# A change to a kernel

A Trainium2 kernel in Tile. Each change is traced through the code before it is run; then its result is given, and at the end why.

## The inputs

The reference program's inputs, by name, type and shape:

~~~text
x: float32 [32, 96, 56, 56]
L0_conv_w1: float32 [576, 96, 1, 1]
L0_conv_g1: float32 [576]
L0_conv_b1: float32 [576]
L0_conv_m1: float32 [576]
L0_conv_v1: float32 [576]
L0_conv_w2: float32 [576, 1, 3, 3]
L0_conv_g2: float32 [576]
L0_conv_b2: float32 [576]
L0_conv_m2: float32 [576]
L0_conv_v2: float32 [576]
L0_conv_se_w1: float32 [24, 576, 1, 1]
L0_conv_se_b1: float32 [24]
L0_conv_se_w2: float32 [576, 24, 1, 1]
L0_conv_se_b2: float32 [576]
L0_conv_w3: float32 [96, 576, 1, 1]
L0_conv_g3: float32 [96]
L0_conv_b3: float32 [96]
L0_conv_m3: float32 [96]
L0_conv_v3: float32 [96]
L1_conv_ln_g: float32 [2, 96]
L1_conv_ln_b: float32 [2, 96]
L1_conv_in_w: float32 [2, 96, 384]
L1_conv_conv_w: float32 [2, 192, 4]
L1_conv_conv_b: float32 [2, 192]
L1_conv_xproj_w: float32 [2, 192, 38]
L1_conv_dt_w: float32 [2, 6, 192]
L1_conv_dt_b: float32 [2, 192]
L1_conv_A_log: float32 [2, 192, 16]
L1_conv_Dp: float32 [2, 192]
L1_conv_out_w: float32 [2, 192, 96]
L1_conv_gp_w: float32 [96, 96]
L1_conv_gp_b: float32 [96]
L1_conv_fus_w: float32 [96, 192]
L1_conv_fus_b: float32 [96]
L1_conv_bn_g: float32 [96]
L1_conv_bn_b: float32 [96]
~~~

## The kernel

This version passes the check below. Parts that the changes do not touch are left out, as marked.

~~~python
import math
from contextlib import ExitStack
import numpy as np
import concourse.bass as bass
import concourse.tile as tile
from concourse import bass_isa, mybir
from concourse._compat import with_exitstack
from concourse.masks import make_identity
F32 = mybir.dt.float32
AF = mybir.ActivationFunctionType
ALU = mybir.AluOpType
AX = mybir.AxisListType
PSUM = bass.MemoryType.PSUM
DRAM = bass.MemoryType.DRAM
EPS = 1e-5
B, C, H, W = 32, 96, 56, 56
L = H * W
HID, RED = 576, 24
NCT = 5
CTP = [128, 128, 128, 128, 64]
NL, NS, DIN, RANK, KC = 2, 16, 192, 6, 4
LC = 784
HB = LC // 2
LP = 512
NQ = L // LC
RB = HB // W
DG = 8
DB, SN = 32, 4
SG = NS // SN
NB = DIN // 64
NT = 2 * NB * SG
TK = 112
NK = LC // TK
ROUND = 12582912.0
PE_TILES = (0, 1)
FOLD = NCT - 1
SEEN = [(ct, r) for ct in PE_TILES for r in range(4)] + [(ct, 0) for ct in range(NCT) if ct not in PE_TILES]
NSEE = len(SEEN)
G1, B1, M1, V1, G2, B2, M2, V2, SEB2, TAP = 0, 1, 2, 3, 4, 5, 6, 7, 8, 9
NHP = TAP + 9
G3, B3, M3, V3, GPB, FUSB, BNG, BNB, LNG, LNB = 0, 1, 2, 3, 4, 5, 6, 7, 8, 10
NCP = 12
@with_exitstack
def conv_mamba_kernel(ctx, tc, a, out):
    nc = tc.nc
    v, s, g, pe, sp = nc.vector, nc.scalar, nc.gpsimd, nc.tensor, nc.sync
    const = ctx.enter_context(tc.tile_pool(name="const", bufs=1))
    dram = ctx.enter_context(tc.tile_pool(name="dram", bufs=1, space=DRAM))
    def halves(ap):
        return ap.rearrange("p (a l) -> p a l", a=2)
    x1d = [out[b] for b in range(B)]
    pred = [dram.tile([C, L], F32, name=f"pred{b}", tag=f"pred{b}") for b in range(B)]
    def load(name, shape):
        t = const.tile(list(shape), F32, name=name, tag=name)
        sp.dma_start(t, a[name])
        return t
    cp = load("cp", [C, NCP])
    epsc = const.tile([128, 1], F32, name="epsc", tag="epsc")
# ... lines 59 to 61 left out
    g2 = const.tile([C, B], F32, name="g2", tag="g2")
    stats = const.tile([C, 2, B * NQ * 2], F32, name="stats", tag="stats")
    pivot = const.tile([C, 1], F32, name="pivot", tag="pivot")
    def bn_fold(pool, gam, bet, mean, var, p, n, name):
        inv = pool.tile([p, n], F32, name=f"inv{name}", tag=f"inv{name}")
        sh = pool.tile([p, n], F32, name=f"sh{name}", tag=f"sh{name}")
        s.activation(inv, var, AF.Sqrt, bias=epsc[:p])
        v.reciprocal(inv, inv)
        v.tensor_mul(inv, inv, gam)
        v.tensor_mul(sh, mean, inv)
        v.tensor_sub(sh, bet, sh)
        return inv, sh
    with ExitStack() as ph:
        wts = ph.enter_context(tc.tile_pool(name="l0w", bufs=1))
        small = ph.enter_context(tc.tile_pool(name="l0s", bufs=2))
        xin = ph.enter_context(tc.tile_pool(name="l0x", bufs=3))
        hp3 = ph.enter_context(tc.tile_pool(name="l0hp", bufs=1))
        hid = ph.enter_context(tc.tile_pool(name="l0h", bufs=13))
        xo = ph.enter_context(tc.tile_pool(name="l0o", bufs=2))
        dps = ph.enter_context(tc.tile_pool(name="l0d", bufs=4, space=PSUM))
        mm = ph.enter_context(tc.tile_pool(name="mm", bufs=2, space=PSUM))
        def banks(name):
            return mm.tile([128, 2, 512], F32, name=name, tag="mm")
        def loadw(name, shape):
            t = wts.tile(list(shape), F32, name=name, tag=name)
            sp.dma_start(t, a[name])
            return t
        def wtile(name, shape):
            return wts.tile(list(shape), F32, name=name, tag=name)
        NPER = 3 + C + RED
# ... lines 92 to 99 left out
        def fake_quant(w, p, shape, name):
            mx = small.tile([p, 1], F32, name=f"mx{name}", tag=f"mx{name}", bufs=1)
            sc = small.tile([p, 1], F32, name=f"sc{name}", tag=f"sc{name}", bufs=1)
            rs = small.tile([p, 1], F32, name=f"rs{name}", tag=f"rs{name}", bufs=1)
            q = small.tile([p, *shape], F32, name=f"q{name}", tag=f"q{name}", bufs=1)
# ... lines 105 to 114 left out
        xs, maps, h2s, pools, se = {}, {}, {}, {}, {}
        def load_x(b):
            if b < B:
                xs[b] = xin.tile([C, L], F32, name=f"x{b}", tag="x")
                sp.dma_start(xs[b], a["x"][b])
# ... lines 120 to 129 left out
        turn = wtile("turn", [128, NSEE, NPER])
# ... lines 131 to 141 left out
        def folded(name, t):
            to = wtile(name, [128, t.shape[-1]])
            for h in range(2):
                sp.dma_start(to[h * 64 : h * 64 + 64], t[:64])
            return to
# ... lines 147 to 158 left out
        diag = wtile("diag", [128, len(PE_TILES), 9, 32])
# ... lines 160 to 162 left out
        NHB = 3
        hpad = []
        for i in range(NHB):
            t = hp3.tile([128, H + 2, W + 2], F32, name=f"hpad{i}", tag=f"hpad{i}")
            v.memset(t, 0.0)
            hpad.append(t)
        hfold = hp3.tile([128, H // 2 + 2, W + 2], F32, name="hfold", tag="hfold")
# ... lines 170 to 210 left out
        def h2(b, ct, half):
            t = h2s[b, ct, half] = hid.tile([128, 4, HB], F32, name=f"h2_{b}_{ct}_{half}", tag="h2")
            return t
        def pooled(b, ct, r, half):
            if b not in pools:
                pools[b] = small.tile([128, 2, NSEE], F32, name=f"pool{b}", tag="pool", bufs=3)
            return pools[b][:, half, SEEN.index((ct, r)) : SEEN.index((ct, r)) + 1]
        def taps_pe(b, ct, half):
# ... lines 219 to 221 left out
            ps = [dps.tile([128, 512], F32, name=f"dw_{b}_{ct}_{half}_{r}", tag="dw") for r in range(4)]
# ... lines 223 to 233 left out
            for r in range(4):
# ... lines 235 to 237 left out
                )
        def taps_dve(b, ct, half, ts):
            if not 0 <= b < B:
                return
# ... lines 242 to 245 left out
            for t in ts:
# ... lines 247 to 252 left out
                else:
                    v.scalar_tensor_tensor(acc, src, tap, acc, ALU.mult, ALU.add)
        def taps_fold(b, ts):
            if not 0 <= b < B:
                return
# ... lines 258 to 267 left out
        def silu_dve(b, ct, half):
            if not 0 <= b < B:
                return
            e = SEEN.index((ct, 0))
            t = h2s[b, ct, half]
            s.activation(t, t, AF.Silu, bias=tsh[:, e], scale=tinv[:, e], accum_out=pooled(b, ct, 0, half))
        def squeeze(b):
            if not 0 <= b < B:
                return
            d = se[b] = {}
            hsum = d["hsum"] = small.tile([128, NSEE], F32, name=f"hsum{b}", tag="hsum")
            pool = pools.pop(b)
            v.tensor_add(hsum[:, : NSEE - 1], pool[:, 0, : NSEE - 1], pool[:, 1, : NSEE - 1])
            v.tensor_copy(hsum[:, NSEE - 1 :], pool[:, 0, NSEE - 1 :])
        def excite1(b):
            if not 0 <= b < B:
                return
            d = se[b]
            p1 = banks(f"se1_{b}")
            for e in range(NSEE):
                pe.matmul(p1[:RED, 0, 0:1], tsew1[:, e, :], d["hsum"][:, e : e + 1], start=e == 0, stop=e == NSEE - 1)
            s1 = d["s1"] = small.tile([RED, 1], F32, name=f"s1_{b}", tag="s1")
            s.activation(s1, p1[:RED, 0, 0:1], AF.Silu, bias=seb1, scale=1.0 / L)
        def excite2(b):
            if not 0 <= b < B:
                return
            d = se[b]
            p2 = banks(f"se2_{b}")
            for e in range(NSEE):
                pe.matmul(p2[:, 0, e : e + 1], tsew2[:, e, :], d["s1"], start=True, stop=True)
            gate = d["gate"] = small.tile([128, NSEE], F32, name=f"gate{b}", tag="gate")
            v.tensor_add(gate, tseb.rearrange("p e o -> p (e o)"), p2[:, 0, :NSEE])
            s.activation(gate, gate, AF.Sigmoid)
        def gated_w3(b):
            if not 0 <= b < B:
                return
            w3s = se[b]["w3s"] = small.tile([128, NSEE, C], F32, name=f"w3s{b}", tag="w3s", bufs=1)
            v.tensor_mul(w3s, tw3, se[b]["gate"].unsqueeze(2).to_broadcast([128, NSEE, C]))
            se[b]["xsum"] = small.tile([C, NQ], F32, name=f"xsum{b}", tag="xsum")
        def project(b, half):
            if not 0 <= b < B:
                return
            w3s = se[b]["w3s"]
            for q in (2 * half, 2 * half + 1):
                ps = banks(f"c3_{b}_{q}")
                for k in range(2):
                    r = 2 * (q - 2 * half) + k
                    for ct in range(NCT):
                        e = SEEN.index((ct, r if ct in PE_TILES else 0))
                        p = slice(half * 64, half * 64 + 64) if ct == FOLD else slice(0, 128)
                        h = h2s[b, ct, 0 if ct == FOLD else half]
                        pe.matmul(ps[:C, k, :HB], w3s[p, e, :], h[p, r, :], start=ct == 0, stop=ct == NCT - 1)
                x1 = se[b]["x1", q] = xo.tile([C, LC], F32, name=f"x1_{b}_{q}", tag="x1")
                s.activation(halves(x1), ps[:C, :, :HB], AF.Identity, bias=sh3, scale=inv3)
                g.tensor_add(x1, x1, xs[b][:, q * LC : (q + 1) * LC])
                sp.dma_start(x1d[b][:, q * LC : (q + 1) * LC], x1)
        def sum_x(b, half):
            if not 0 <= b < B:
                return
            for q in (2 * half, 2 * half + 1):
                v.tensor_reduce(se[b]["xsum"][:, q : q + 1], se[b].pop(("x1", q)), AX.X, ALU.add)
            if half == 1:
                xm = se[b]["xm"] = small.tile([C, 1], F32, name=f"xmean{b}", tag="xmean")
                v.tensor_reduce(xm, se[b]["xsum"], AX.X, ALU.add)
        def global_branch(b):
# ... lines 333 to 337 left out
            gp = small.tile([C, 1], F32, name=f"gp{b}", tag="gp")
# ... lines 339 to 381 left out
    with ExitStack() as ph:
        wts = ph.enter_context(tc.tile_pool(name="l1w", bufs=1))
        dpool = ph.enter_context(tc.tile_pool(name="l1da", bufs=2, space=PSUM))
        cpool = ph.enter_context(tc.tile_pool(name="l1c", bufs=1, space=PSUM))
        ypool = ph.enter_context(tc.tile_pool(name="l1y", bufs=1, space=PSUM))
        pp = ph.enter_context(tc.tile_pool(name="l1p", bufs=2, space=PSUM))
        udram = ph.enter_context(tc.tile_pool(name="l1u", bufs=3, space=DRAM))
        init = ExitStack()
        once = init.enter_context(tc.tile_pool(name="l1i", bufs=1))
        def loadw(name, shape, pool=wts, by=sp):
            t = pool.tile(list(shape), F32, name=name, tag=name)
            by.dma_start(t, a[name])
            return t
        def bank(name):
            return pp.tile([128, 512], F32, name=name, tag="p")
        def wt(shape, tag, bufs, n):
            return work.tile(shape, F32, name=f"{tag}_{n}", tag=tag, bufs=bufs)
        cen = loadw("cen", [C, C])
        mean1 = loadw("mean1", [C, 1])
        inw = loadw("inw", [C, NL, 2 * DIN], once)
        oww = loadw("outw", [C, NL, 2, C], once)
        dpc = loadw("dp", [C, NL, 2, KC + 3], once)
        eye = wts.tile([128, 128], F32, name="eye", tag="eye")
        make_identity(nc, eye)
        rel = wts.tile([128, DB], F32, name="rel", tag="rel")
        v.tensor_reduce(rel, eye.rearrange("p (m s) -> p m s", s=SN), AX.X, ALU.add)
        def pieces():
            for k, c, o, hc, c0 in ((0, 64, 0, 0, 0), (1, DB, 0, 0, 64), (1, DB, DB, 1, 0), (2, 64, 0, 1, DB)):
                for h in range(2):
                    yield slice(h * 64 + o, h * 64 + o + c), k, h, slice(c0, c0 + c), hc
        outw = wts.tile([128, NL, NB, C], F32, name="outw", tag="outwb")
        dp = wts.tile([128, NL, NB, 2], F32, name="dp", tag="dpb")
        for to, k, h, src, hc in pieces():
            sp.dma_start(outw[to, :, k, :], a["outw"][src, :, hc, :])
            s.dma_start(dp[to, :, k, :], a["dp"][src, :, hc, KC + 1 : KC + 3])
        araw = loadw("acol", [128, NL, NT], once, s)
        move = once.tile([128, SG, DG, SN], F32, name="move", tag="move")
        v.tensor_copy(move, eye.rearrange("p (j s d) -> p j d s", j=SG, s=SN))
        acol = wts.tile([128, SG, NL, 2 * NB], F32, name="acol", tag="acolb")
        ps = bank("acol")
        for j in range(SG):
            for m in range(DB // DG):
                pe.matmul(
                    ps[m * 32 : m * 32 + 32, j * NL * 2 * NB : (j + 1) * NL * 2 * NB], move[:, j].rearrange("p d s -> p (d s)"),
                    araw[:, :, m :: DB // DG], start=True, stop=True,
                )
        s.activation(acol, ps[:, : SG * NL * 2 * NB].rearrange("p (j i t) -> p j i t", j=SG, i=NL), AF.Exp)
        v.tensor_scalar(acol, acol, -1.0, None, ALU.mult)
        wz = wts.tile([C + 1, NL, DIN], F32, name="wz", tag="wz")
        wx = wts.tile([C + 1, NL, KC, DIN], F32, name="wx", tag="wx")
        lnb = once.tile([C, NL, C + 1], F32, name="lnb", tag="lnb")
        v.memset(lnb, 0.0)
        inx = once.tile([C + 1, NL, DIN], F32, name="inx", tag="inx")
# ... lines 435 to 455 left out
        wbc = wts.tile([128, NL, NB, 64], F32, name="wbc", tag="wbc")
        g.memset(wbc, 0.0)
        wd = wts.tile([128, NL, NB, 64], F32, name="wd", tag="wd")
        g.memset(wd, 0.0)
        dd = wts.tile([128, NL, NB, 64], F32, name="dd", tag="dd")
        for to, k, h, src, hc in pieces():
# ... lines 462 to 467 left out
        outt = once.tile([C, DIN], F32, name="outt", tag="outt")
# ... lines 469 to 477 left out
        for k in range(NB):
            ps = bank(f"wf_{k}")
            for h in range(2):
                r = slice(h * 64, h * 64 + 64)
                pe.matmul(ps[r, :C], outt[:, k * 64 : k * 64 + 64], fusw[:, 0, :], start=True, stop=True)
            v.tensor_copy(outw[:, NL - 1, k, :], ps[:, :C])
        state = [wts.tile([128, NT], F32, name=f"state{i}", tag=f"state{i}") for i in range(NL)]
        xn = wts.tile([C + 1, KC - 1 + LC], F32, name="xn", tag="xn")
        g.memset(xn[C : C + 1, :], 1.0)
        tails = [wts.tile([C + 1, KC - 1], F32, name=f"tail{i}", tag=f"tail{i}") for i in range(NL)]
        init.close()
        work = ph.enter_context(tc.tile_pool(name="l1", bufs=1))
        MAIN = "natural_log_exp_and_others"
        nch = B * NQ
        TURNS = (range(NK - NK // 2), range(NK - NK // 2, NK))
        units = [(0, 0), (1, 0)]
        for c in range(2, nch):
            units += [(c, 0), (c - 2, 1)]
        units += [(nch - 2, 1), (nch - 1, 1)]
        data = [{} for _ in units]
        seqs = {}
        def through(t, func):
            s.activation(t, t, func)
            s.preload_act_table_set(MAIN)
        both = [slice(h * 64, h * 64 + 64) for h in range(2)]
        def cols(h):
            return slice(h * HB, h * HB + HB)
        def prepare(n):
            c, i = units[n]
            b, q = divmod(c, NQ)
            d = data[n]
            def load():
                if i == 0:
                    seqs[c, 0] = wt([C, LC], "seq0", 3, n)
                    sp.dma_start(seqs[c, 0], x1d[b][:, q * LC : (q + 1) * LC])
            def center(h):
                ps = d["cen", h] = bank(f"cen_{n}_{h}")
                pe.matmul(ps[:C, :HB], cen, seqs[c, i][:, cols(h)], start=True, stop=True)
            def square(h):
                if h == 0:
                    d["sq"] = wt([C, LC], "sq", 1, n)
                s.activation(d["sq"][:, cols(h)], d["cen", h][:C, :HB], AF.Square)
            def variance():
                ps = d["var"] = bank(f"var_{n}")
                for k in range(NK):
                    pe.matmul(ps[:TK, k : k + 1], d["sq"][:, k * TK : (k + 1) * TK], mean1, start=True, stop=True)
            def root():
                va = d["va"] = wt([TK, NK], "va", 1, n)
                rs = d["rs"] = d["var"][:TK, 16 : 16 + NK]
                s.activation(va, d["var"][:TK, :NK], AF.Identity, bias=epsc[:TK])
                s.activation(rs, va, AF.Ln)
                s.activation(rs, rs, AF.Exp, scale=-0.5)
                if q > 0:
                    s.copy(xn[:, : KC - 1], tails[i])
            def newton(step):
                va, rs = d["va"], d["rs"]
                if step == 0:
                    d["nw"] = wt([TK, NK], "nw", 1, n)
                    v.scalar_tensor_tensor(d["nw"], rs, -0.5, va, ALU.mult, ALU.mult)
                if step == 1:
                    v.tensor_mul(d["nw"], d["nw"], rs)
                if step == 2:
                    to = wt([TK, NK], "rs", 1, n)
                    v.scalar_tensor_tensor(to, d["nw"], 1.5, rs, ALU.add, ALU.mult)
                    d["rs"] = to
                    if q == 0:
                        g.memset(xn[:, : KC - 1], 0.0)
            def turn(m):
                ps = d["ct", m] = bank(f"ct_{n}_{m}")
                for k in TURNS[m]:
                    o = (k - TURNS[m][0]) * C
                    pe.matmul(ps[:TK, o : o + C], seqs[c, i][:, k * TK : (k + 1) * TK], cen, start=True, stop=True)
            def normalise(m):
                if m == 0:
                    d["xt"] = wt([TK, NK, C], "xt", 1, n)
                for k in TURNS[m]:
                    o = (k - TURNS[m][0]) * C
                    s.activation(d["xt"][:, k, :], d["ct", m][:TK, o : o + C], AF.Copy, scale=d["rs"][:, k : k + 1])
            def turn_back(h):
                ps = d["xn", h] = bank(f"xn_{n}_{h}")
                for k in range(NK):
                    lo, hi = max(k * TK, h * HB), min((k + 1) * TK, h * HB + HB)
                    if lo < hi:
                        pe.matmul(
                            ps[:C, lo - h * HB : hi - h * HB], d["xt"][:, k, :],
                            eye[:TK, lo - k * TK : hi - k * TK], start=True, stop=True,
                        )
            def normal(h):
                to = xn[:C, KC - 1 + h * HB : KC - 1 + h * HB + HB]
                s.copy(to, d["xn", h][:C, :HB])
            def trail():
                if q + 1 < NQ:
                    s.copy(tails[i], xn[:, LC:])
            def conv(k, taps):
                if taps[0] == 0:
                    d["xs", k] = bank(f"xs_{n}_{k}")
                for o in taps:
                    for h in range(2):
                        pe.matmul(
                            d["xs", k][h * 64 : h * 64 + 64, :HB], wx[:, i, o, k * 64 : k * 64 + 64],
                            xn[:, o + h * HB : o + h * HB + HB], start=o == 0, stop=o == KC - 1,
                        )
            def keep(tag, bufs, ps, k):
                if k == 0:
                    d[tag] = wt([128, NB, HB], tag, bufs, n)
                if tag == "dl":
                    s.activation(d[tag][:, k, :], d[ps, k][:, :HB], AF.Identity, bias=dp[:, i, k, 0:1])
                else:
                    s.copy(d[tag][:, k, :], d[ps, k][:, :HB])
            def gate(k):
                ps = d["zp", k] = bank(f"z_{n}_{k}")
                for h in range(2):
                    pe.matmul(
                        ps[h * 64 : h * 64 + 64, :HB], wz[:, i, k * 64 : k * 64 + 64],
                        xn[:, KC - 1 + h * HB : KC - 1 + h * HB + HB], start=True, stop=True,
                    )
            def project_bc():
                ps = d["bcp"] = bank(f"bc_{n}")
                for k in range(NB):
                    for r in both:
                        pe.matmul(ps[r, :HB], wbc[r, i, k], d["xc"][r, k, :], start=k == 0, stop=k == NB - 1)
            def store_bc():
                bc = d["bcs"] = wt([128, HB], "bcs", 1, n)
                s.copy(bc, d["bcp"][:, :HB])
                d["bc"] = udram.tile([2 * NS, LC], F32, name=f"bcd_{n}", tag="bcd")
                for h in range(2):
                    sp.dma_start(d["bc"][:, cols(h)], bc[h * 64 : h * 64 + 2 * NS, :])
            def project_dt(k):
                ps = d["dtp", k] = bank(f"dt_{n}_{k}")
                for r in both:
                    pe.matmul(ps[r, :HB], wd[r, i, k, :], d["bcs"][r, :], start=True, stop=True)
            def spread(tag, t, ks):
                if tag not in d:
                    d[tag] = udram.tile([DIN, LC], F32, name=f"{tag}d_{n}", tag=f"{tag}d")
                for h in range(2):
                    to = d[tag][:, cols(h)].rearrange("(k m) l -> m k l", k=NB)
                    sp.dma_start(to[:, ks], t[h * 64 : h * 64 + 64, ks])
            def softplus():
                through(d["dl"], AF.Softplus)
                spread("delta", d["dl"], slice(0, NB))
            def bring_x(k):
                d["up", k] = bank(f"up_{n}_{k}")
                s.copy(d["up", k][:, :HB], d["xc"][:, k])
            def input_u(k):
                if k == NB - 1:
                    d["us"] = wt([128, NB, HB], "us", 1, n)
                    g.tensor_mul(d["us"][:, k], d["dl"][:, k], d["xc"][:, k])
                    return
                v.tensor_mul(d["us"][:, k], d["dl"][:, k], d["up", k][:, :HB])
                spread("u", d["us"], slice(0, 1) if k == 0 else slice(1, NB))
            late, then = (9, 4) if n in (3, len(units) - 1) else (0, 0)
            steps = [(-4, load)]
            for h in range(2):
                steps += [(-1 + h + late, lambda h=h: center(h)), (-1 + 1 + h + late, lambda h=h: square(h))]
            steps += [(-1 + 2 + late, variance), (-1 + 3 + late, root), *[(t + late, lambda m=m: newton(m)) for m, t in enumerate((2, 2, 3))]]
            for h in range(2):
                steps += [(7 + h + then, lambda h=h: turn(h)), (8 + h + then, lambda h=h: normalise(h))]
                steps += [(9 + h + then, lambda h=h: turn_back(h)), (10 + h + then, lambda h=h: normal(h))]
            steps += [(11 + 3 + then, trail)]
            for k in range(NB):
                t = (12, 14, 16)[k] + then
                steps += [(t, lambda k=k: conv(k, (0, 1))), (t + 1, lambda k=k: conv(k, (2, 3)))]
                steps += [((14, 16, 18)[k] + then, lambda k=k: keep("xc", 3, "xs", k))]
            steps += [(18.5 + then, lambda: through(d["xc"], AF.Silu)), (20 + then, project_bc), (21 + then, store_bc)]
            for k in range(NB):
                steps += [((17, 19, 21)[k] + then, lambda k=k: gate(k)), ((18, 20, 22)[k] + then, lambda k=k: keep("z", 3, "zp", k))]
                steps += [((22, 22, 23)[k] + then, lambda k=k: project_dt(k)), ((23, 23, 24)[k] + then, lambda k=k: keep("dl", 1, "dtp", k))]
            steps += [(26.5 + then, lambda: through(d["z"], AF.Silu)), (34.5 + then, softplus), (35 + then, lambda: input_u(NB - 1))]
            steps += [(34 + then, lambda: bring_x(0)), (36 + then, lambda: input_u(0))]
            steps += [(38 + then, lambda: bring_x(1)), (39 + then, lambda: input_u(1))]
            return steps
        def finish(n):
            c, i = units[n]
            b, q = divmod(c, NQ)
            d = data[n]
            def project(k):
                if k is None:
                    old = seqs.pop((c, i))
                    through = eye[:C, :C] if i + 1 < NL else fusw[:, 0, :]
                    for h in range(2):
                        d["o", h] = bank(f"o_{n}_{h}")
                        pe.matmul(d["o", h][:C, :HB], through, old[:, cols(h)], start=True, stop=False)
                    return
                for h in range(2):
                    r = slice(h * 64, h * 64 + 64)
                    pe.matmul(d["o", h][:C, :HB], outw[r, i, k, :], d["z"][r, k, :], start=False, stop=k == NB - 1)
            def store(h):
                if i + 1 < NL:
                    if h == 0:
                        seqs[c, i + 1] = wt([C, LC], f"seq{i + 1}", 3, n)
                    s.copy(seqs[c, i + 1][:, cols(h)], d["o", h][:C, :HB])
                    return
                if h == 0:
                    d["pre"] = wt([C, LC], "pre", 1, n)
                at = 2 * c + h
                s.activation(
                    d["pre"][:, cols(h)], d["o", h][:C, :HB], AF.Identity, bias=g2[:, b : b + 1],
                    accum_out=stats[:, 0, at : at + 1],
                )
                if at == 0:
                    s.activation(pivot, stats[:, 0, 0:1], AF.Copy, scale=-1.0 / HB)
                squares = wt([C, HB], "squares", 1, at)
                s.activation(squares, d["pre"][:, cols(h)], AF.Square, bias=pivot, accum_out=stats[:, 1, at : at + 1])
            def count():
                if i + 1 == NL:
                    sp.dma_start(pred[b][:, q * LC : (q + 1) * LC], d["pre"])
                data[n] = {}
            return [
                (4, lambda: [project(k) for k in (None, 0, 1)]), (5, lambda: project(2)),
                (6, lambda: store(0)), (7, lambda: store(1)), (8, count),
            ]
        LAG = 5
        def place(t):
            k, r = divmod(t, 2 * SG)
            return k, r // 2, r % 2
        def fetch(at, tags):
            n, t = divmod(at, NT)
            if not 0 <= n < len(units):
                return
            k, j, p = place(t)
            d = data[n]
            for tag in tags:
                if tag in ("delta", "u"):
                    if j == 0:
                        if p == 0:
                            d[tag, k] = wt([128, 2, LC], f"{tag}b", 2, f"{n}_{t}")
                        to = d[tag, k][:, p, :]
                        c0 = DB * (2 * k + p)
                        sp.dma_start(to, d[tag][c0 : c0 + DB, :].unsqueeze(1).to_broadcast([DB, SN, LC]))
                elif k == 0 and p == 0:
                    to = d[tag, j] = wt([128, LC], tag, 4 if tag == "B" else 5, f"{n}_{t}")
                    c0 = "BC".index(tag) * NS + j * SN
                    sp.dma_start(to, d["bc"][c0 : c0 + SN, :].unsqueeze(0).to_broadcast([DB, SN, LC]))
        das, bxs, hhs, hcs, cps, yps = {}, {}, {}, {}, {}, {}
        def decay(at):
            n, t = divmod(at, NT)
            i, d = units[n][1], data[n]
            k, j, p = place(t)
            das[at] = dpool.tile([128, 2 * 512], F32, name=f"da_{at}", tag="da")
            s.activation(das[at][:, :LC], d["delta", k][:, p, :], AF.Exp, scale=acol[:, j, i, 2 * k + p : 2 * k + p + 1])
        def bring(at):
            n, t = divmod(at, NT)
            k, j, p = place(t)
            if p == 1:
                cps[at] = cpool.tile([128, LP], F32, name=f"cp_{at}", tag="cp")
                s.copy(cps[at], data[n]["C", j][:, :LP])
        def beside(x):
            return x.unsqueeze(1).to_broadcast([128, 2, x.shape[-1]])
        def inject(at):
            n, t = divmod(at, NT)
            k, j, p = place(t)
            if p == 0:
                bx = wt([128, 2, LC], "bx", 3, at)
                g.tensor_mul(bx, data[n]["u", k], beside(data[n]["B", j]))
                for p in range(2):
                    bxs[at + p] = bx[:, p, :]
        def scan(at):
            n, t = divmod(at, NT)
            (c, i), d = units[n], data[n]
            k, j, p = place(t)
            if p == 0:
                hhs[at] = wt([128, 2, LC], "hh", 3, at)
                hcs[at] = wt([128, 2, LC], "hc", 4, at)
            v.tensor_tensor_scan(
                hhs[at - p][:, p, :], das.pop(at)[:, :LC], bxs.pop(at), state[i][:, t : t + 1] if c % NQ else 0.0,
                ALU.mult, ALU.add,
            )
        def product(at):
            if place(at % NT)[2] == 1:
                v.tensor_mul(hcs[at - 1][:, :, :LP], hhs[at - 1][:, :, :LP], beside(cps.pop(at)))
        def rest(at):
            n, t = divmod(at, NT)
            k, j, p = place(t)
            if p == 1:
                g.tensor_mul(hcs[at - 1][:, :, LP:], hhs[at - 1][:, :, LP:], beside(data[n]["C", j][:, LP:]))
        def save(at):
            n, t = divmod(at, NT)
            c, i = units[n]
            if place(t)[2] == 1:
                hh = hhs.pop(at - 1)
                if c % NQ + 1 < NQ:
                    s.copy(state[i][:, t - 1 : t + 1], hh[:, :, LC - 1])
        def reduce(at):
            n, t = divmod(at, NT)
            i, d = units[n][1], data[n]
            k, j, p = place(t)
            if p == 0:
                return
            if j == 0:
                yps[k] = ypool.tile([128, 512], F32, name=f"y_{n}_{k}", tag="y")
                for r in both:
                    pe.matmul(yps[k][r, :HB], dd[r, i, k, :], d["xc"][r, k, :], start=True, stop=False, skip_group_check=True)
            hc = hcs.pop(at - 1)
            for h in range(2):
                for p in range(2):
                    r0 = h * 64 + p * DB
                    pe.matmul(
                        yps[k][r0 : r0 + DB, :HB], rel, hc[:, p, h * HB : h * HB + HB],
                        start=False, stop=j == SG - 1, skip_group_check=True,
                    )
        def gated(at):
            n, t = divmod(at, NT)
            k, j, p = place(t)
            if j == SG - 1 and p == 1:
                d = data[n]
                v.tensor_mul(d["z"][:, k, :], d["z"][:, k, :], yps.pop(k)[:, :HB])
        total = len(units) * NT
        todo, early = {}, {}
        for n in reversed(range(len(units))):
            for t, step in prepare(n):
                (todo if t % 1 == 0 else early).setdefault((n - 2) * NT + math.ceil(t), []).append(step)
            for t, step in finish(n):
                todo.setdefault((n + 1) * NT + t, []).append(step)
        s.preload_act_table_set(MAIN)
        with tc.manual_schedule():
            for at in range(min(todo), total + NT):
                if 0 <= at + 4 < total:
                    inject(at + 4)
                if 0 <= at + 1 < total:
                    decay(at + 1)
                if 0 <= at < total:
                    bring(at)
                for step in early.get(at, ()):
                    step()
                if 0 <= at - LAG - 1 < total:
                    gated(at - LAG - 1)
                if 0 <= at < total:
                    scan(at)
                if 0 <= at - 1 < total:
                    product(at - 1)
                if 0 <= at - 2 < total:
                    save(at - 2)
                if 0 <= at < total:
                    rest(at)
                if 0 <= at - LAG < total:
                    reduce(at - LAG)
                for step in todo.get(at, ()):
                    step()
                fetch(at + 8, ("delta", "u", "C"))
                fetch(at + 9, ("B",))
    with ExitStack() as ph:
        last = ph.enter_context(tc.tile_pool(name="last", bufs=6))
        one = ph.enter_context(tc.tile_pool(name="last1", bufs=1))
        mv = one.tile([C, 2], F32, name="mv", tag="mv")
        off = one.tile([C, 1], F32, name="off", tag="off")
# ... lines 823 to 828 left out
        for b in range(B):
            pre = last.tile([C, L], F32, name=f"lp{b}", tag="lp")
# ... lines 831 to 836 left out
    l1 = {k[len("L1_conv_"):]: x for k, x in f.items() if k.startswith("L1_conv_")}
    def tiles(x):
        x = x.reshape(HID, -1)
        x = np.concatenate([x, np.zeros((NCT * 128 - HID, x.shape[1]), x.dtype)])
        return x.reshape(NCT, 128, -1).transpose(1, 0, 2)
# ... lines 842 to 844 left out
    at = np.arange(128)
# ... lines 846 to 872 left out
def kernel(**inputs):
# ... lines 874 to 877 left out
    for name, x in _layout(inputs).items():
        arrays[f"in_{name}_dram"] = x
        aps[name] = nc.dram_tensor(f"in_{name}_dram", x.shape, mybir.dt.from_np(x.dtype), kind="ExternalInput").ap()
    out = nc.dram_tensor("out_0_dram", (B, C, L), F32, kind="ExternalOutput").ap()
# ... lines 882 to 886 left out
~~~

## The check

Each version is built for the chip and then run in the instruction-level simulator with its race detector on. The run must end, and the outputs must be finite and agree with the reference within bounds. A version can fail by a data race, a semaphore race, a deadlock, NaN or inf, wrong values, a read of memory that it has not written, or a refusal by the build. The simulator fills memory that was never written with NaN and refuses most reads of bytes that still belong to an earlier tile. Tile gives a tile its slot at its first write; tiles of one tag take their slots in the order in which the code first writes them, while other ready work may be reordered; a deadlock over slots is found when the kernel is built. The race detector takes semaphore waits and drains, with what follows from them, as order. Queue order serves between TensorE's matmuls and transposes, except in the row-tile case below; on another engine it does not order a compute instruction's write after an earlier compute instruction's read, whatever the distance. It also counts as data races, when nothing orders them, two engines on one PSUM bank and 32-partition quadrant, reads included; two matmuls from different row tiles of one tiling mode into one bank and quadrant; and two Pool instructions in which different Q7 cores both read or both write the same 16 partitions, the cores being counted from each operand's start partition. A wait on an engine's compute instruction covers its earlier compute instructions. Most reads of SBUF or PSUM bytes last written under another tensor's name are refused, padding included.

## Change 1, to the kernel above

~~~diff
--- before.py
+++ after.py
@@ -21,7 +21,7 @@
 NL, NS, DIN, RANK, KC = 2, 16, 192, 6, 4
 LC = 784
 HB = LC // 2
-LP = 512
+LP = 400
 NQ = L // LC
 RB = HB // W
 DG = 8
@@ -32,6 +32,11 @@
 TK = 112
 NK = LC // TK
 ROUND = 12582912.0
+PEJ = 0
+TB = 120
+TOFF, TCOL, TSZ = (0, 120, 211, 301), (0, 120, 211, 302), (120, 91, 91, 91)
+TW = TCOL[-1] + TSZ[-1]
+TR = 8 * TW
 PE_TILES = (0, 1)
 FOLD = NCT - 1
 SEEN = [(ct, r) for ct in PE_TILES for r in range(4)] + [(ct, 0) for ct in range(NCT) if ct not in PE_TILES]
@@ -404,7 +409,11 @@
         eye = wts.tile([128, 128], F32, name="eye", tag="eye")
         make_identity(nc, eye)
         rel = wts.tile([128, DB], F32, name="rel", tag="rel")
-        v.tensor_reduce(rel, eye.rearrange("p (m s) -> p m s", s=SN), AX.X, ALU.add)
+        v.tensor_reduce(rel, eye.rearrange("p (s m) -> p m s", s=SN), AX.X, ALU.add)
+        bsel = wts.tile([128, 2, SN], F32, name="bsel", tag="bsel")
+        for h in range(2):
+            c0 = h * 64 + PEJ * SN
+            v.tensor_copy(bsel[:, h, :], eye[:, c0 : c0 + SN])
         def pieces():
             for k, c, o, hc, c0 in ((0, 64, 0, 0, 0), (1, DB, 0, 0, 64), (1, DB, DB, 1, 0), (2, 64, 0, 1, DB)):
                 for h in range(2):
@@ -415,16 +424,20 @@
             sp.dma_start(outw[to, :, k, :], a["outw"][src, :, hc, :])
             s.dma_start(dp[to, :, k, :], a["dp"][src, :, hc, KC + 1 : KC + 3])
         araw = loadw("acol", [128, NL, NT], once, s)
-        move = once.tile([128, SG, DG, SN], F32, name="move", tag="move")
-        v.tensor_copy(move, eye.rearrange("p (j s d) -> p j d s", j=SG, s=SN))
+        pick = once.tile([128, NS, 2 * DB - DG], F32, name="pick", tag="pick")
+        v.memset(pick, 0.0)
+        v.tensor_copy(pick[:, :, DB - DG : DB], eye.rearrange("p (s d) -> p s d", s=NS))
         acol = wts.tile([128, SG, NL, 2 * NB], F32, name="acol", tag="acolb")
         ps = bank("acol")
+        na = DB // DG
         for j in range(SG):
-            for m in range(DB // DG):
-                pe.matmul(
-                    ps[m * 32 : m * 32 + 32, j * NL * 2 * NB : (j + 1) * NL * 2 * NB], move[:, j].rearrange("p d s -> p (d s)"),
-                    araw[:, :, m :: DB // DG], start=True, stop=True,
-                )
+            for sg in range(SN):
+                for m in range(na):
+                    pe.matmul(
+                        ps[sg * DB : sg * DB + DB, j * NL * 2 * NB : (j + 1) * NL * 2 * NB],
+                        pick[:, j * SN + sg, (na - 1 - m) * DG : (na - 1 - m) * DG + DB],
+                        araw[:, :, m::na], start=m == 0, stop=m == na - 1, skip_group_check=True,
+                    )
         s.activation(acol, ps[:, : SG * NL * 2 * NB].rearrange("p (j i t) -> p j i t", j=SG, i=NL), AF.Exp)
         v.tensor_scalar(acol, acol, -1.0, None, ALU.mult)
         wz = wts.tile([C + 1, NL, DIN], F32, name="wz", tag="wz")
@@ -484,20 +497,28 @@
         state = [wts.tile([128, NT], F32, name=f"state{i}", tag=f"state{i}") for i in range(NL)]
         xn = wts.tile([C + 1, KC - 1 + LC], F32, name="xn", tag="xn")
         g.memset(xn[C : C + 1, :], 1.0)
+        none = once.tile([TB, TR + 2], F32, name="none", tag="none")
+        v.memset(none, 0.0)
+        zdram = ph.enter_context(tc.tile_pool(name="l1z", bufs=1, space=DRAM))
+        bdiag = [zdram.tile([TB * (TR + 2)], F32, name=f"bdiag{i}", tag=f"bdiag{i}") for i in range(2)]
+        for t in bdiag:
+            sp.dma_start(t.rearrange("(p r) -> p r", p=TB), none)
         tails = [wts.tile([C + 1, KC - 1], F32, name=f"tail{i}", tag=f"tail{i}") for i in range(NL)]
         init.close()
         work = ph.enter_context(tc.tile_pool(name="l1", bufs=1))
         MAIN = "natural_log_exp_and_others"
         nch = B * NQ
         TURNS = (range(NK - NK // 2), range(NK - NK // 2, NK))
-        units = [(0, 0), (1, 0)]
-        for c in range(2, nch):
-            units += [(c, 0), (c - 2, 1)]
-        units += [(nch - 2, 1), (nch - 1, 1)]
+        BACK = 3
+        units = [(c, 0) for c in range(BACK)]
+        for c in range(BACK, nch):
+            units += [(c, 0), (c - BACK, 1)]
+        units += [(c, 1) for c in range(nch - BACK, nch)]
         data = [{} for _ in units]
         seqs = {}
-        def through(t, func):
-            s.activation(t, t, func)
+        def through(ts, func):
+            for t in ts:
+                s.activation(t, t, func)
             s.preload_act_table_set(MAIN)
         both = [slice(h * 64, h * 64 + 64) for h in range(2)]
         def cols(h):
@@ -508,14 +529,14 @@
             d = data[n]
             def load():
                 if i == 0:
-                    seqs[c, 0] = wt([C, LC], "seq0", 3, n)
+                    seqs[c, 0] = wt([C, LC], "seq1", 4, f"{n}_x") if c == BACK else wt([C, LC], "seq0", 3, n)
                     sp.dma_start(seqs[c, 0], x1d[b][:, q * LC : (q + 1) * LC])
             def center(h):
                 ps = d["cen", h] = bank(f"cen_{n}_{h}")
                 pe.matmul(ps[:C, :HB], cen, seqs[c, i][:, cols(h)], start=True, stop=True)
             def square(h):
                 if h == 0:
-                    d["sq"] = wt([C, LC], "sq", 1, n)
+                    d["sq"] = wt([128, LC], "sx", 1, n)[:C]
                 s.activation(d["sq"][:, cols(h)], d["cen", h][:C, :HB], AF.Square)
             def variance():
                 ps = d["var"] = bank(f"var_{n}")
@@ -549,7 +570,7 @@
                     pe.matmul(ps[:TK, o : o + C], seqs[c, i][:, k * TK : (k + 1) * TK], cen, start=True, stop=True)
             def normalise(m):
                 if m == 0:
-                    d["xt"] = wt([TK, NK, C], "xt", 1, n)
+                    d["xt"] = wt([128, LC], "sx", 1, f"{n}_t")[:TK, : NK * C].rearrange("p (k c) -> p k c", k=NK)
                 for k in TURNS[m]:
                     o = (k - TURNS[m][0]) * C
                     s.activation(d["xt"][:, k, :], d["ct", m][:TK, o : o + C], AF.Copy, scale=d["rs"][:, k : k + 1])
@@ -612,9 +633,39 @@
                 for h in range(2):
                     to = d[tag][:, cols(h)].rearrange("(k m) l -> m k l", k=NB)
                     sp.dma_start(to[:, ks], t[h * 64 : h * 64 + 64, ks])
+            def turn_b():
+                ps = d["bt"] = bank(f"bt_{n}")
+                for b in range(4):
+                    pe.matmul(
+                        ps[: TSZ[b], b * 2 * SN : (b + 1) * 2 * SN], d["bcs"][:, TOFF[b] : TOFF[b] + TSZ[b]],
+                        bsel.rearrange("p h s -> p (h s)"), start=True, stop=True,
+                    )
+            def diagonal():
+                bt = wt([TB, 4, 2, SN], "bt", 1, n)
+                ps = d["bt"][:, : 8 * SN].rearrange("p (b h s) -> p b h s", b=4, h=2)
+                z = TSZ[-1]
+                s.copy(bt[:, 0], ps[:TB, 0])
+                s.copy(bt[:z, 1:], ps[:z, 1:])
+                to = bdiag[n % 2].rearrange("(p r) -> p r", p=TB)[:, :TR].rearrange("p (e h x) -> p e h x", e=2, h=2)
+                for h in range(2):
+                    sp.dma_start(to[:, :, h, :2], bt[:, 0, h].rearrange("p (e s) -> p e s", e=2))
+                    for e in range(2):
+                        sp.dma_start(
+                            to[:z, e, h, 2 * TSZ[0] :].rearrange("p (b y) -> p b y", b=3)[:, :, :2],
+                            bt[:z, 1:, h, 2 * e : 2 * e + 2],
+                        )
+            def turn_u(k):
+                ps = d["utp", k] = bank(f"ut_{n}_{k}")
+                for b in range(4):
+                    pe.transpose(ps[: TSZ[b], b * 128 : b * 128 + 128], d["us"][:, k, TOFF[b] : TOFF[b] + TSZ[b]], eye)
+            def keep_u(k):
+                ut = d["ut", k] = wt([TB, 4, 2, 64], "ut", 3, f"{n}_{k}")
+                ps = d["utp", k].rearrange("p (b h m) -> p b h m", b=4, h=2)
+                z = TSZ[-1]
+                s.copy(ut[:, 0], ps[:TB, 0])
+                s.copy(ut[:z, 1:], ps[:z, 1:])
             def softplus():
-                through(d["dl"], AF.Softplus)
-                spread("delta", d["dl"], slice(0, NB))
+                through([d["dl"]], AF.Softplus)
             def bring_x(k):
                 d["up", k] = bank(f"up_{n}_{k}")
                 s.copy(d["up", k][:, :HB], d["xc"][:, k])
@@ -625,27 +676,28 @@
                     return
                 v.tensor_mul(d["us"][:, k], d["dl"][:, k], d["up", k][:, :HB])
                 spread("u", d["us"], slice(0, 1) if k == 0 else slice(1, NB))
-            late, then = (9, 4) if n in (3, len(units) - 1) else (0, 0)
-            steps = [(-4, load)]
+            steps = [(-14, load)]
             for h in range(2):
-                steps += [(-1 + h + late, lambda h=h: center(h)), (-1 + 1 + h + late, lambda h=h: square(h))]
-            steps += [(-1 + 2 + late, variance), (-1 + 3 + late, root), *[(t + late, lambda m=m: newton(m)) for m, t in enumerate((2, 2, 3))]]
-            for h in range(2):
-                steps += [(7 + h + then, lambda h=h: turn(h)), (8 + h + then, lambda h=h: normalise(h))]
-                steps += [(9 + h + then, lambda h=h: turn_back(h)), (10 + h + then, lambda h=h: normal(h))]
-            steps += [(11 + 3 + then, trail)]
+                steps += [(-10.4 + h, lambda h=h: center(h)), (-9.8 + h, lambda h=h: square(h))]
+            steps += [(-6.4, variance), (-5.8, root), *[(t, lambda m=m: newton(m)) for m, t in enumerate((-5.4, -5.3, -4.9))]]
+            for m in range(2):
+                steps += [(-4.5 + m, lambda m=m: turn(m)), (-3.9 + m, lambda m=m: normalise(m))]
+                steps += [(-2.5 + m, lambda m=m: turn_back(m)), (-1.9 + m, lambda m=m: normal(m))]
+            steps += [(-0.7, trail)]
             for k in range(NB):
-                t = (12, 14, 16)[k] + then
-                steps += [(t, lambda k=k: conv(k, (0, 1))), (t + 1, lambda k=k: conv(k, (2, 3)))]
-                steps += [((14, 16, 18)[k] + then, lambda k=k: keep("xc", 3, "xs", k))]
-            steps += [(18.5 + then, lambda: through(d["xc"], AF.Silu)), (20 + then, project_bc), (21 + then, store_bc)]
+                for taps, t in ((((0, 1), 1.5), ((2, 3), 2.5)), (((0,), 2.6), ((1,), 3.5), ((2, 3), 4.5)), (((0, 1), 9.5), ((2, 3), 10.5)))[k]:
+                    steps += [(t, lambda k=k, taps=taps: conv(k, taps))]
+                steps += [((3.1, 5.1, 11.1)[k], lambda k=k: keep("xc", 3, "xs", k))]
+                steps += [((11.5, 12.5, 13.5)[k], lambda k=k: gate(k)), ((12.2, 13.1, 14.1)[k], lambda k=k: keep("z", 3, "zp", k))]
+            steps += [(17.5, project_bc), (18.1, store_bc), (18.5, turn_b), (19.1, diagonal)]
             for k in range(NB):
-                steps += [((17, 19, 21)[k] + then, lambda k=k: gate(k)), ((18, 20, 22)[k] + then, lambda k=k: keep("z", 3, "zp", k))]
-                steps += [((22, 22, 23)[k] + then, lambda k=k: project_dt(k)), ((23, 23, 24)[k] + then, lambda k=k: keep("dl", 1, "dtp", k))]
-            steps += [(26.5 + then, lambda: through(d["z"], AF.Silu)), (34.5 + then, softplus), (35 + then, lambda: input_u(NB - 1))]
-            steps += [(34 + then, lambda: bring_x(0)), (36 + then, lambda: input_u(0))]
-            steps += [(38 + then, lambda: bring_x(1)), (39 + then, lambda: input_u(1))]
-            return steps
+                steps += [(19.6 + k, lambda k=k: project_dt(k)), (20.2 + k, lambda k=k: keep("dl", 1, "dtp", k))]
+                steps += [((38.6, 46.6, 52.6)[k], lambda k=k: turn_u(k)), ((39.2, 47.2, 53.05)[k], lambda k=k: keep_u(k))]
+            steps += [(32.1, lambda: spread("delta", d["dl"], slice(0, NB))), (33.0, lambda: input_u(NB - 1))]
+            steps += [(33.6, lambda: bring_x(0)), (34.1, lambda: input_u(0))]
+            steps += [(35.2, lambda: bring_x(1)), (36.1, lambda: input_u(1))]
+            bursts = [(15, lambda: through([d["xc"], d["z"]], AF.Silu)), (31, softplus)]
+            return steps, bursts
         def finish(n):
             c, i = units[n]
             b, q = divmod(c, NQ)
@@ -664,7 +716,7 @@
             def store(h):
                 if i + 1 < NL:
                     if h == 0:
-                        seqs[c, i + 1] = wt([C, LC], f"seq{i + 1}", 3, n)
+                        seqs[c, i + 1] = wt([C, LC], f"seq{i + 1}", 4, n)
                     s.copy(seqs[c, i + 1][:, cols(h)], d["o", h][:C, :HB])
                     return
                 if h == 0:
@@ -676,17 +728,16 @@
                 )
                 if at == 0:
                     s.activation(pivot, stats[:, 0, 0:1], AF.Copy, scale=-1.0 / HB)
-                squares = wt([C, HB], "squares", 1, at)
-                s.activation(squares, d["pre"][:, cols(h)], AF.Square, bias=pivot, accum_out=stats[:, 1, at : at + 1])
+                s.activation(d["o", h][:C, :HB], d["pre"][:, cols(h)], AF.Square, bias=pivot, accum_out=stats[:, 1, at : at + 1])
             def count():
                 if i + 1 == NL:
                     sp.dma_start(pred[b][:, q * LC : (q + 1) * LC], d["pre"])
                 data[n] = {}
             return [
-                (4, lambda: [project(k) for k in (None, 0, 1)]), (5, lambda: project(2)),
-                (6, lambda: store(0)), (7, lambda: store(1)), (8, count),
+                (5.5, lambda: [project(k) for k in (None, 0, 1)]), (6.5, lambda: project(2)),
+                (7.1, lambda: store(0)), (8.1, lambda: store(1)), (9, count),
             ]
-        LAG = 5
+        LAG = 4
         def place(t):
             k, r = divmod(t, 2 * SG)
             return k, r // 2, r % 2
@@ -703,18 +754,45 @@
                             d[tag, k] = wt([128, 2, LC], f"{tag}b", 2, f"{n}_{t}")
                         to = d[tag, k][:, p, :]
                         c0 = DB * (2 * k + p)
-                        sp.dma_start(to, d[tag][c0 : c0 + DB, :].unsqueeze(1).to_broadcast([DB, SN, LC]))
-                elif k == 0 and p == 0:
-                    to = d[tag, j] = wt([128, LC], tag, 4 if tag == "B" else 5, f"{n}_{t}")
+                        sp.dma_start(to, d[tag][c0 : c0 + DB, :].unsqueeze(0).to_broadcast([SN, DB, LC]))
+                elif tag == "diag":
+                    if t == 0:
+                        to = d["diag"] = wt([TB, TR], "diag", 1, n)
+                        sp.dma_start(to, bdiag[n % 2][: TB * TR].rearrange("(p r) -> p r", p=TB))
+                elif k == 0 and p == 0 and (tag, j) != ("B", PEJ):
+                    to = d[tag, j] = wt([128, LC], tag, 3 if tag == "B" else 4, f"{n}_{t}")
                     c0 = "BC".index(tag) * NS + j * SN
-                    sp.dma_start(to, d["bc"][c0 : c0 + SN, :].unsqueeze(0).to_broadcast([DB, SN, LC]))
+                    sp.dma_start(to, d["bc"][c0 : c0 + SN, :].unsqueeze(1).to_broadcast([SN, DB, LC]))
         das, bxs, hhs, hcs, cps, yps = {}, {}, {}, {}, {}, {}
+        def by_pe(at):
+            return place(at % NT)[1] == PEJ
+        def lend(at):
+            if by_pe(at) and at % 2 == 0:
+                to = wt([128, 2, LC], "bx", 3, at)
+                for p in range(2):
+                    das[at + p] = to[:, p, :]
         def decay(at):
             n, t = divmod(at, NT)
             i, d = units[n][1], data[n]
             k, j, p = place(t)
-            das[at] = dpool.tile([128, 2 * 512], F32, name=f"da_{at}", tag="da")
-            s.activation(das[at][:, :LC], d["delta", k][:, p, :], AF.Exp, scale=acol[:, j, i, 2 * k + p : 2 * k + p + 1])
+            if not by_pe(at):
+                das[at] = dpool.tile([128, 2 * 512], F32, name=f"da_{at}", tag="da")[:, :LC]
+            s.activation(das[at], d["delta", k][:, p, :], AF.Exp, scale=acol[:, j, i, 2 * k + p : 2 * k + p + 1])
+        def fill(at):
+            n, t = divmod(at, NT)
+            d = data[n]
+            k, j, p = place(t)
+            ps = dpool.tile([128, 2 * 512], F32, name=f"bp_{at}", tag="da")
+            bxs[at] = ps[:, :LC]
+            dg = d["diag"].rearrange("p (e h x s) -> p e h x s", e=2, h=2, s=2)
+            for h in range(2):
+                for b in range(4):
+                    z, o, x = TSZ[b], h * HB + TOFF[b], TCOL[b]
+                    for sg in range(SN):
+                        pe.matmul(
+                            ps[sg * DB : sg * DB + DB, o : o + z], d["ut", k][:z, b, h, p * DB : p * DB + DB],
+                            dg[:z, sg // 2, h, x : x + z, sg % 2], start=True, stop=True, skip_group_check=True,
+                        )
         def bring(at):
             n, t = divmod(at, NT)
             k, j, p = place(t)
@@ -726,7 +804,7 @@
         def inject(at):
             n, t = divmod(at, NT)
             k, j, p = place(t)
-            if p == 0:
+            if p == 0 and j != PEJ:
                 bx = wt([128, 2, LC], "bx", 3, at)
                 g.tensor_mul(bx, data[n]["u", k], beside(data[n]["B", j]))
                 for p in range(2):
@@ -737,9 +815,8 @@
             k, j, p = place(t)
             if p == 0:
                 hhs[at] = wt([128, 2, LC], "hh", 3, at)
-                hcs[at] = wt([128, 2, LC], "hc", 4, at)
             v.tensor_tensor_scan(
-                hhs[at - p][:, p, :], das.pop(at)[:, :LC], bxs.pop(at), state[i][:, t : t + 1] if c % NQ else 0.0,
+                hhs[at - p][:, p, :], das.pop(at), bxs.pop(at), state[i][:, t : t + 1] if c % NQ else 0.0,
                 ALU.mult, ALU.add,
             )
         def product(at):
@@ -749,6 +826,7 @@
             n, t = divmod(at, NT)
             k, j, p = place(t)
             if p == 1:
+                hcs[at - 1] = wt([128, 2, LC], "hc", 3, at)
                 g.tensor_mul(hcs[at - 1][:, :, LP:], hhs[at - 1][:, :, LP:], beside(data[n]["C", j][:, LP:]))
         def save(at):
             n, t = divmod(at, NT)
@@ -783,18 +861,32 @@
                 v.tensor_mul(d["z"][:, k, :], d["z"][:, k, :], yps.pop(k)[:, :HB])
         total = len(units) * NT
         todo, early = {}, {}
-        for n in reversed(range(len(units))):
-            for t, step in prepare(n):
-                (todo if t % 1 == 0 else early).setdefault((n - 2) * NT + math.ceil(t), []).append(step)
+        for n in range(len(units)):
+            steps, bursts = prepare(n)
+            for t, step in steps:
+                todo.setdefault((n - 2) * NT + math.floor(t), []).append((t % 1, step))
+            for t, step in bursts:
+                early.setdefault((n - 2) * NT + t, []).append(step)
             for t, step in finish(n):
-                todo.setdefault((n + 1) * NT + t, []).append(step)
+                todo.setdefault((n + 1) * NT + math.floor(t), []).append((t % 1, step))
+        for items in todo.values():
+            items.sort(key=lambda x: x[0])
+        def ahead(at):
+            return (2, 1) if at % NT == 0 else (4, 3)
         s.preload_act_table_set(MAIN)
         with tc.manual_schedule():
             for at in range(min(todo), total + NT):
+                for m in (2, 4):
+                    if 0 <= at + m < total and by_pe(at + m) and (at + m) % 2 == 0 and ahead(at + m)[0] == m:
+                        lend(at + m)
                 if 0 <= at + 4 < total:
                     inject(at + 4)
-                if 0 <= at + 1 < total:
+                if 0 <= at + 1 < total and not by_pe(at + 1):
                     decay(at + 1)
+                for x in range(at, at + 5):
+                    pair = x // 2 * 2
+                    if 0 <= x < total and by_pe(x) and pair - ahead(pair)[x - pair] == at:
+                        decay(x)
                 if 0 <= at < total:
                     bring(at)
                 for step in early.get(at, ()):
@@ -809,12 +901,17 @@
                     save(at - 2)
                 if 0 <= at < total:
                     rest(at)
+                if 0 <= at + 1 < total and by_pe(at + 1):
+                    fill(at + 1)
                 if 0 <= at - LAG < total:
                     reduce(at - LAG)
-                for step in todo.get(at, ()):
+                for _, step in todo.get(at, ()):
                     step()
-                fetch(at + 8, ("delta", "u", "C"))
+                fetch(at + 9, ("delta",))
+                fetch(at + 8, ("u",))
                 fetch(at + 9, ("B",))
+                fetch(at + 5, ("C",))
+                fetch(at + 7, ("diag",))
     with ExitStack() as ph:
         last = ph.enter_context(tc.tile_pool(name="last", bufs=6))
         one = ph.enter_context(tc.tile_pool(name="last1", bufs=1))
~~~

### Trace

1. Hunks in order.
 - Constants: `LP` 512→400; `PEJ`, `TB`, `TOFF`, `TCOL`, `TSZ`, `TW`=393, `TR`=3144.
 - Setup: `rel` regrouped; new `bsel`; `pick` replaces `move`; `acol` by accumulation; `none` and two DRAM `bdiag`.
 - Units: `BACK`=3; `through` takes a list; seq0 3, seq1 4 slots; `sq` and `xt` share tag sx.
 - Prepare: `turn_b`, `diagonal`, `turn_u`, `keep_u`, a new time table with `bursts`.
 - Finish: later times; squares go to `d["o", h]`; `LAG` 4.
 - Scan side: state-major broadcasts, tags diag, B 3, C 4, hc 3; `lend`, `fill`, decay to SBUF for j=0; new loop order.

2. Partition order. `rel` sums eye over s in "(s m)", so row s*32+m goes to column m. Delta uses `unsqueeze(0)` into [SN, DB, LC], and B and C `unsqueeze(1)`: row s*32+d in each. For `acol`, the window `(na-1-m)*DG` puts the block stored at 24..31 at m*8..m*8+7. Row sg*32+m*8+d thus receives araw row (j*4+sg)*8+d, column m::4. The widest window ends at 24+32=56, the size of `pick`. All agree.

3. Does `start=m == 0` wipe earlier `acol` results? The Trainium skill's PSUM page says a first matmul clears the bits of bank × quadrant and leaves the data. Each (j, sg) group of four ends before the next begins in its quadrant, so finished columns stay.

4. The diagonal in DRAM. It is written with row pitch 3146 and read with pitch 3144, so row p shifts by 2p elements, which is x=p. Block 0 lands on x=p, p≤119. The rest `2*TSZ[0]:` is 786-240=546=3*182, so blocks 1 to 3 start at x=120, 211, 302, matching `TCOL`; the last x is 302+90=392<393. Columns covered are 0..119, 120..210, 211..301, 301..391; 301 is written twice with one value. Zeros elsewhere come from `none` over all 120*3146 elements, and each reuse rewrites the same positions. Nothing is unwritten.

5. `fill` addresses. For h=1, block 0 spans 392..512, ending on the bank edge; block 1 starts at 512. No matmul crosses a bank, and all 784 columns are written in four quadrants. K is 120 or 91, both on partitions from 0, so no 32- or 64-row tiles arise. Output sg*32+d gets `ut[l, b, h, p*32+d]` times B of state sg; `bt` splits s as (e s), read as `sg // 2`, `sg % 2`. Rows beyond 91 of `ut` and `bt` are neither written nor read.

6. `turn_b`: `bsel` takes eye columns h*64+0..3, the B rows of each half of `bcs`. The other `bcs` rows must be finite, since zero times NaN spreads; `s.copy(bc, d["bcp"][:, :HB])` writes all 128, from 64-column `wbc` that was zeroed first. Closed.

7. Scan operands: for j=0, `das` is SBUF and `bxs` PSUM; otherwise the reverse. That leaves one PSUM input, as the PSUM page requires of VectorE.

8. Two pp slots, by tick modulo 24 (birth–last read):
 - conv 1.5–3.1, 2.6–5.1; turn_u(2) 4.6–5.05; the two `o` 5.5–8.1.
 - conv(2) 9.5–11.1; bring_x(0) 9.6–10.1; bring_x(1) 11.2–12.1.
 - gates 11.5–12.2, 12.5–13.1, 13.5–14.1; cen 13.6–14.2, 14.6–15.2; turn_u(0) 14.6–15.2.
 - bc 17.5–18.1; var 17.6–19.1; turn_b 18.5–19.1.
 - turn and dt pairs from 19.5/19.6 to 20.1/20.2, likewise 20 and 21; turn_back 21.5–22.1 sits with dt(2) 21.6–22.2; turn_back(1) 22.5–23.1 with turn_u(1) 22.6–23.2.
 In the 21 group turn(1) ended at 21.1 and dt(1) at 21.2. Never three at once.

9. Other PSUM: da 2×2 banks, cp, y and p×2 make eight. `fill(at+1)` follows `scan(at)`, so only two da tiles live. y: `gated` of group k falls at 8k+12, the next y at 8k+13. cp: `bring` every second tick, `product` one tick later.

10. bx, three slots. At tick P-2 with P=24n: pair P-2 awaits its scan, P+2 is injected, P is lent; P-4 was scanned by P-3. Three. For P=8, `lend` is at 4 and the count is 4, 6, 8. Decays of a lent pair are at P-4 and P-3 (or P-2, P-1); deltab was fetched at P-9. Both orders fit.

11. hc is born in `rest` at its odd tick and read by `reduce` four later: births at a, a+2, a+4, three slots. `product` runs one tick after, so the key exists. hh needs two. C slot j is last used at 17+2j and refilled at 19+2j; B last injected at 12+2j, refilled at 15+2j; diag last read at tick 16, refilled at 17; ut's k=0 read ends at tick 0, long before its slot returns.

12. Sequences. Could layer 1 look up a missing key? Unit 4 is (0,1): `center` at 48-11=37, `store` at 31 and 32. The last, (127,1), is n=255: 252*24+13 against stores at 252*24+7 and +8. seq0: c=0,1,2 fill three, c=3 borrows seq1 at tick 10; c=4 loads at 58 after c=0 ended at 29. seq1's fifth tile is stored at 103, after c=3's project at 101. Steady life is under seven units for one tile per two units, four slots.

13. Shared buffers. xn: the next unit's root copy or memset comes at 18.2 or later, its `normal` at 22.1, after the last gate at 13.5. sx: sq is read at 17.6, xt born at 20.1, last read at 22.5. dl is last read at 36.1, rewritten at 44.2; us 52.6 against 57; xc 69 against 75; z 78.5 against 84.2. `data[n]` is cleared after the last gate at tick 4 and project at 6.5.

14. Squares written into `d["o", h]`: the write comes after a ScalarE read of the same bytes. The second activation reads `pre`, produced by the first, so the wait on that result covers the earlier read.

15. SBUF space in bytes. Work: seq0 9408, seq1 12544, sx 3136, small 96, xc and z 28224, dl 4704, bcs 1568, us 4704, bt 128, ut 6144, pre 3136, deltab and ub 25088, B 9408, C 12544, diag 12576, bx, hh and hc 56448: 189856. Printed weights come to about 19400, printed constants to about 2300, `fusw` perhaps 768: near 212300, against about 212992 (208 KiB). The constants of lines 59–61 and the weights of 435–477 are partly left out, so this cannot be finished; the printed sum fits. `none` and `pick` are returned before `work` opens.

16. No fault stands on the printed lines. The riskiest new access is the read of the diagonal through a differing row pitch, closed by `sp.dma_start(t.rearrange("(p r) -> p r", p=TB), none)` and the matching `TCOL`. What remains is the narrow SBUF margin, a build refusal if unseen tiles exceed it. Forecast: a pass.

Verdict before the run: it passes the check (chance of passing: 82 in 100).

### Result

The version passed the check. It also gave the right result on a Trainium2 chip.

## Why change 1 passed

A near version deadlocked:

~~~text
DeadlockException: Deadlock detected!
Tile seq0_3_28715 (needed by I-28716, InstDMACopy from kernel.py::533) is waiting for a slot of tag 'seq0' of pool 'l1' (bufs=3); all of that tag's slots are held by seq0_0_28034, seq0_1_28117, seq0_2_28269.
If the tiles on a line above must be live at the same time, raise bufs= for their tag or give some of them another tag.
  line 981, in kernel: with tile.TileContext(nc) as tc:
~~~

From that version to this one:

~~~diff
--- before.py
+++ after.py
@@ -530,5 +530,5 @@
             def load():
                 if i == 0:
-                    seqs[c, 0] = wt([C, LC], "seq0", 3, n)
+                    seqs[c, 0] = wt([C, LC], "seq1", 4, f"{n}_x") if c == BACK else wt([C, LC], "seq0", 3, n)
                     sp.dma_start(seqs[c, 0], x1d[b][:, q * LC : (q + 1) * LC])
             def center(h):
@@ -876,5 +876,4 @@
         s.preload_act_table_set(MAIN)
         with tc.manual_schedule():
-            from concourse.tile import free_sbuf_bytes_per_partition as _f
             for at in range(min(todo), total + NT):
                 for m in (2, 4):
@@ -914,5 +913,4 @@
                 fetch(at + 5, ("C",))
                 fetch(at + 7, ("diag",))
-            print("FREE", _f(tc))
     with ExitStack() as ph:
         last = ph.enter_context(tc.tile_pool(name="last", bufs=6))
~~~

The riskiest place is the x-input slots at start-up. With `BACK = 3` the first four units are chunks 0 to 3 of layer 0, and `(-14, load)` puts unit 3's load at tick 24 − 14 = 10. Chunk 0's input is last read by `finish(0)`'s project at tick 29, so four inputs live at once.

The near version took all four from "seq0" with three slots. Its message names exactly that: `seq0_3_28715` waiting, `seq0_0`, `seq0_1` and `seq0_2` holding. Likely the cycle closes on the SP queue: under `manual_schedule` later fetches stand behind the blocked DMA, and scans leading to tick 29 need them.

This version closes it with `wt([C, LC], "seq1", 4, f"{n}_x") if c == BACK`, borrowing a slot still empty. Layer-1 inputs are stored at 31, 55 and 79; the next, at 103, follows the borrowed tile's last read at 101. Chunk 4 loads at 58, after 29.

The earlier kernel loaded chunk 3 as unit 4, at 48 − 4 = 44, after chunk 0's project at 28, so three slots sufficed. The rule, slots of a tag freed before the next first write, comes from the check's description and the message together.

The trace in hindsight. Step 12 decided it: it has the loan at tick 10, chunk 4's load at 58 against 29, and the fifth "seq1" tile at 103 against 101. All recount correctly. It does not say that three "seq0" slots alone would deadlock, which the near run shows.

Step 5's last sentence holds only for blocks 1 to 3: block 0 of `ut` and `bt` is written and read up to row 119, as in `s.copy(bt[:, 0], ps[:TB, 0])`. 

Step 15 rested partly on left-out weights and constants. Its work sum of 189856 recounts, and the successful build settles the narrow SBUF margin. The pass also settles for the checker the diagonal's row pitch in step 4, the two bank slots in step 8 and the write over `d["o", h]` in step 14. The separate chip run gave the right result.

To carry over. When a change loads tiles earlier or lengthens the lag between two layers under a manual schedule, count the live tiles of each tag during start-up as well as in the steady state, comparing each first write with the last use, read or write, of the tile whose slot it needs.
